# A change to a kernel

A Trainium2 kernel in raw Bass. Each change is traced through the code before it is run; then its result is given, and at the end why.

## The inputs

From the reference program:

~~~python
kernel_name = 'mk_decoder_preln_d1_seqx_r4_0c82c5'
~~~

The reference program's inputs, by name, type and shape:

~~~text
x: float32 [16, 128, 256]
ctx_1024: float32 [16, 128, 256]
mask_1x1xSxS2_bk0: bool [1, 1, 128, 128]
L0_attn_W_Q: float32 [16, 64, 256]
L0_attn_b_Q: float32 [16, 64]
L0_attn_W_K: float32 [16, 64, 256]
L0_attn_b_K: float32 [16, 64]
L0_attn_W_V: float32 [16, 64, 256]
L0_attn_b_V: float32 [16, 64]
L0_attn_W_O: float32 [16, 256, 64]
L0_attn_b_O: float32 [256]
L0_xattn_Wq: float32 [256, 256]
L0_xattn_bq: float32 [256]
L0_xattn_Wk: float32 [256, 256]
L0_xattn_bk: float32 [256]
L0_xattn_Wv: float32 [256, 256]
L0_xattn_bv: float32 [256]
L0_xattn_Wo: float32 [256, 256]
L0_xattn_bo: float32 [256]
L0_ffn_gate_w: float32 [8, 256]
L0_ffn_gate_b: float32 [8]
L0_ffn_rms_w: float32 [8]
L0_ffn_w1: float32 [8, 256, 512]
L0_ffn_b1: float32 [8, 512]
L0_ffn_w2: float32 [8, 512, 256]
L0_ffn_b2: float32 [8, 256]
~~~

## The kernel

This version passes the check below. Parts that the changes do not touch are left out, as marked.

~~~python
# ... lines 1 to 5 stand in the diff
F32R = mybir.dt.float32r
U8 = mybir.dt.uint8
ALU = mybir.AluOpType
ACT = mybir.ActivationFunctionType
AX = mybir.AxisListType
P = 128
D = 256
KD = D // P
GROUPS = 4
TILES = 4
GT = TILES * P
QUADS = 16
PERIOD = QUADS
HEADS = 16
DH1, DH2 = 64, 16
# ... lines 21 to 33 stand in the diff
def nth(count, ph, g, i):
# ... lines 35 to 42 stand in the diff
SLOT_F2 = Count(2, (16, 16, 0))
SLOT_F4 = Count(4, (16, 16, 0))
QK = Count(0, (16, 4, 0))
QK_F1 = Count(1, (16, 4, 0))
KHALF = Count(0, (8, 0, 0))
VJ = Count(0, (16, 2, 0))
VJ_F1 = Count(1, (16, 2, 0))
OPROJ = Count(2, (8, 2, 0))
GRP = Count(0, (1, 1, 1))
GRP_F1 = Count(1, (1, 1, 1))
CTX = Count(0, (0, 1, 0))
MSTEP = Count(0, (0, 0, MCH))
MSTEP_F2 = Count(2, (0, 0, MCH))
MSTEP_F4 = Count(4, (0, 0, MCH))
def xte(ph, g, k):
    return (g if ph == 1 else g + GROUPS if ph == 2 else 0) * KD + k + 1
def xpe(ph, g, i):
# ... lines 60 to 65 stand in the diff
        def sb(name, shape, dt):
            return ctx.enter_context(nc.sbuf_tensor(name, shape, dt))
        def bank(name):
            return ctx.enter_context(nc.psum_tensor(name, [P, 512], F32))
        def sem(name):
            return ctx.enter_context(nc.semaphore(name))
        arena = sb("arena", [P, MCH * 2 * PIECE], F32R)
        work = (N1 + N2) * 2 * PIECE
        def piece(i, lo, k, a, b):
            at = i * 2 * PIECE + lo * PIECE + k * 256
            return arena[:, at + a:at + b]
        def region(cols):
# ... lines 78 to 80 left out
            return arena[:, at:at + cols]
        V = region(4096).rearrange("p (r t h s c) -> p r t h s c", r=2, t=TILES, h=4, s=2)
        K = region(4096).rearrange("p (r s b h c) -> p r s b h c", r=2, s=2, b=TILES, h=2)
# ... lines 84 to 91 stand in the diff
        QS = arena[0:96, 12288:16384].rearrange("p (r u t) -> p r u t", r=2, u=4)
        PT = sb("PT", [P, 2, 2, 512], F32R)
        XT = sb("XT", [P, 2, KD, GT], F32R)
        CT = [sb("CT", [P, 2, KD, GT], F32R)[:, :, :, :],
              arena[:, KEYS + 2048:KEYS + 4096].rearrange("p (s k t) -> p s k t", s=2, k=KD)]
        XA = arena[:, 8192:10240].rearrange("p (s k t) -> p s k t", s=2, k=KD)
        gate = sb("gate", [P, KD, 2, EXPERTS], F32R)
        probs = sb("probs", [P, 4, 512], F32)
        xs = sb("xs", [P, GROUPS * TILES, D], F32)
        xn = sb("xn", [P, TILES, D], F32)
# ... lines 102 to 107 stand in the diff
        b2sum = sb("b2sum", [P, D], F32)
        gst = sb("gst", [P, KD * EXPERTS], F32)
        msk = sb("msk", [P, P], U8)
# ... lines 111 to 118 left out
        ve = sb("ve", [P, TILES], F32)
        rstd = sb("rstd", [P, TILES], F32)
        lg = sb("lg", [P, 5, TILES * EXPERTS], F32)
# ... lines 122 to 127 stand in the diff
        stage = nc.dram_tensor("stage", (2, 2, 2, P, GT), F32, kind="Internal").ap()
        A0, A1, S0, S1, T, O, Y0, Y1 = (bank(n) for n in ("A0", "A1", "S0", "S1", "T", "O", "Y0", "Y1"))
        S, Y = (S0, S1), (Y0, Y1)
        H = (A0, A1, S0, S1)
# ... lines 132 to 141 left out
        w_in = [sem(f"w_in{i}") for i in range(4)]
# ... lines 143 to 146 left out
        w_split = sem("w_split")
        k_half = sem("k_half")
        w_low = sem("w_low")
# ... lines 150 to 152 left out
        e_hi = sem("e_hi")
        e_split = sem("e_split")
# ... lines 155 to 159 left out
        pt_ps = sem("pt_ps")
        pt_hi = sem("pt_hi")
        pt_lo = sem("pt_lo")
        pv_ps = sem("pv_ps")
        o_part = sem("o_part")
        o_sum = sem("o_sum")
        o_hi = sem("o_hi")
        o_lo = sem("o_lo")
        v_zero = sem("v_zero")
        oproj = sem("oproj")
# ... lines 170 to 173 left out
        v_hi = sem("v_hi")
        v_lo = sem("v_lo")
# ... lines 176 to 182 left out
        c_lo = sem("c_lo")
# ... lines 184 to 208 left out
        kq_first = sem("kq_first")
# ... lines 210 to 218 left out
        SKIP = 4
# ... lines 220 to 236 left out
        def opening(g):
            return isinstance(g, int) and g == 0
# ... lines 239 to 244 left out
        def steps(name, ph, g, v, lag=0):
# ... lines 246 to 300 left out
            if name == "aggr":
                second = ph == 1 and isinstance(g, int) and g == 1
# ... lines 303 to 319 left out
        def run(order, does, ph, g, earlier, slots=PERIOD, later=()):
# ... lines 321 to 349 left out
        MIXED = (7, 11)
        FIRST_EXPERTS = (4, 5, 6, 7, 12, 13)
        LEAD = len(FIRST_EXPERTS)
# ... lines 353 to 360 stand in the diff
        def v2_raw(g, job):
            return bank1(g, 4 + job)[:, :].rearrange("p (u h c) -> p u h c", h=2, c=DH2)
        def w_order(i):
# ... lines 364 to 366 left out
        def weight_ready(eng, j):
            i = WEIGHTS[j]
            if i in BY_DVE:
                eng.wait_ge(w_split, BY_DVE.index(i) + 1)
            else:
                eng.wait_ge(w_low, BY_POOL.index(i) + 1)
# ... lines 373 to 377 left out
        WEIGHTS = [i for g in range(2) for n in range(PERIOD) for i in weight_slots(g, n)]
        LOW_BY_DVE = {(0, 1): (1,), (0, 4): (0, 2), (0, 7): (4,), (0, 12): (8,), (1, 0): (12,), (1, 5): (16,)}
        BY_DVE = [i for slot in LOW_BY_DVE.values() for i in slot]
        BY_POOL = [i for i in WEIGHTS if i not in BY_DVE]
# ... lines 382 to 449 left out
        def _(sp):
            def tokens(g):
                sp.dma_start(xs[:, TILES * g:TILES * (g + 1), :], x[g]).then_inc(x_in, 16)
# ... lines 453 to 455 left out
            for t in range(2):
                sp.dma_start(xs[:, t:t + 1, :], x[0][:, t:t + 1, :]).then_inc(x_tile[t], 16)
            for i in range(4):
                sp.dma_start(wst[:, i, :], pieces[w_piece(i)]).then_inc(w_in[i], 16)
            for j in range(4, N1 + N2):
                weight_ready(sp, j - 4)
                sp.dma_start(wst[:, j % 4, :], pieces[w_piece(j)]).then_inc(w_in[j % 4], 16)
                if 6 <= j < 5 + GROUPS:
                    tokens(j - 5)
                if j == 10:
# ... lines 466 to 476 stand in the diff
                        sp.wait_ge(oproj, nth(OPROJ, 0, GROUPS - 1, CHUNKS1 - 1))
                    else:
                        sp.wait_ge(k_zero, 2)
                        sp.wait_ge(qk_ps, nth(QK, 0, GROUPS - 1, 15))
                else:
                    sp.wait_ge(scores_ps, nth(SLOT, 1, g, 8 * r + 7 - QUADS))
            def stage_keys(g, r):
                sp.wait_ge(qk_lo, nth(QK_F1, 1, g, CROSS.index((r, 1))))
                if g > 0:
                    sp.wait_ge(kq_in[r], KQ_IN * g)
                for s in range(2):
                    sp.dma_start(stage[r, 0, s], KP[:, r, s, :].bitcast(F32)).then_inc(k_staged[r], 16)
            def stage_queries(g, r):
                sp.wait_ge(qk_lo, nth(QK_F1, 1, g, CROSS.index((r, 0))))
                if g > 0:
                    sp.wait_ge(kq_in[r], KQ_IN * g)
# ... lines 493 to 499 stand in the diff
                    stack_free(g, r)
                sp.wait_ge(k_staged[r], STAGED * (g + 1))
                for i, s in enumerate((0, 1, 0)):
                    for h in range(2):
                        sp.dma_start(KS[32 * i + 16 * h:32 * i + 16 * h + 16, r, us, h, :].bitcast(F32),
# ... lines 505 to 511 stand in the diff
                    sp.dma_start(QS[32 * i:32 * i + 32, r, us, :].bitcast(F32),
                                 stage[r, 1, s].rearrange("(u d) t -> d u t", d=32)[:, us, :]
                                 ).then_inc(kq_in[r], 16)
# ... lines 515 to 529 stand in the diff
                    context(g + 1)
                if g == 0:
# ... lines 532 to 541 left out
                    stack_queries(0, 1)
                else:
# ... lines 544 to 551 stand in the diff
                    sp.wait_ge(fin, 2 * g + j + 1)
                    sp.dma_start(out[g][:, 2 * j:2 * j + 2, :], yo[:, 2 * j:2 * j + 2, :]).then_inc(out_dma, 16)
            sp.wait_ge(out_dma, GROUPS * 32)
        @block.tensor
        def _(pe):
            def three(acc, lhs, rhs, first=True, last=True, shared=False):
                for i, (a, b) in enumerate(((0, 0), (0, 1), (1, 0))):
                    mm = pe.matmul(acc, lhs[a], rhs[b], start=first and i == 0,
                                   stop=last and i == 2, skip_group_check=shared)
                return mm
# ... lines 562 to 566 left out
            def bank_free(g, i):
                if g > 0 and i == 0:
                    pe.wait_ge(v_lo, nth(VJ_F1, 1, g - 1, g == 1))
                elif g == 0 and i == 0:
                    pe.wait_ge(v_lo, nth(VJ_F1, 0, GROUPS - 1, 15))
# ... lines 572 to 578 left out
            def project_qk(ph, g, job, halves):
# ... lines 580 to 599 left out
                for k in halves:
                    if ph == 0 and opening(g) and job == 0:
                        tokens_done(ph, g, k)
                    mm = three(bank[:, :], [piece(i, s, k, col, col + P) for s in (0, 1)],
# ... lines 604 to 606 left out
            def project_v(ph, g, job, halves):
                if ph == 0:
                    if opening(g) and job == 2:
                        pe.wait_ge(v_lo, nth(VJ_F1, ph, g, 0))
                    elif not (opening(g) and job < 4):
                        pe.wait_ge(v_lo, nth(VJ_F1, ph, g, job - 1))
# ... lines 613 to 618 left out
                else:
                    if 0 in halves:
                        bank_free(g, 4 + job)
                    pe.wait_ge(c_lo, nth(CTX, 1, g, 0))
# ... lines 623 to 625 left out
                for t, acc in tiles:
                    for k in range(KD):
                        mm = three(acc,
                                   [src[:, s, k, t * P:(t + 1) * P] for s in (0, 1)],
                                   [piece(i, s, k, 0, D) for s in (0, 1)],
                                   k == 0, k == KD - 1)
                if 1 in halves:
                    mm.then_inc(v_ps, 1)
            def scores(ph, g, n):
                c = n // 2
# ... lines 636 to 643 stand in the diff
                pe.wait_ge(exped, nth(SLOT_F2, ph, g, n - 2))
                if ph == 1:
                    pe.sem_inc(pe_gate, 1)
                    pe.matmul(S[n % 2][:, :].rearrange("p (u c) -> p u c", u=4), identr[:, :],
# ... lines 648 to 661 stand in the diff
            def transpose_probs(ph, g, n):
                pe.wait_ge(normed, nth(SLOT, ph, g, n))
                pe.wait_ge(pt_lo, nth(SLOT_F1, ph, g, n - 1))
                for u in range(4):
                    mm = pe.transpose(T[:, u * P:(u + 1) * P], probs[:, n % 4, u * P:(u + 1) * P],
                                      ident[:, :])
                mm.then_inc(pt_ps, 1)
# ... lines 669 to 676 stand in the diff
                        pe.wait_ge(v_lo, nth(VJ_F1, ph, g, 4 * cp + 2 * (n % 2) + 1))
                    for u in range(4):
                        b, h = 2 * (n % 2) + u // 2, u % 2
                        v4 = V[:, cp % 2, b, 2 * (c % 2) + h, :, :]
                        pe.matmul(O[:, u * P:(u + 1) * P], v4.rearrange("p s c -> p (s c)"),
                                  PT[:, n % 2, 0, u * P:(u + 1) * P], start=True, stop=False,
                                  skip_group_check=True)
                        mm = pe.matmul(O[0:DH1, u * P:(u + 1) * P], v4[:, 0, :],
# ... lines 685 to 698 stand in the diff
                if ph == 0:
                    pe.wait_ge(o_lo, nth(SPLIT_F2, ph, g, 2 * c + tiles[0] // 2))
                    i, k = 4 * (c // 2) + 3, c % 2
                else:
                    pe.wait_ge(o_lo, nth(SPLIT_F2, ph, g, c))
                    i, k = N1 + 3, c
# ... lines 705 to 709 left out
                for t in tiles:
                    mm = three(Y[t // 2][:, (t % 2) * D:(t % 2 + 1) * D],
# ... lines 712 to 714 left out
                if tiles[-1] == TILES - 1:
                    mm.then_inc(oproj, 1)
            def transpose_tokens(ph, g, banks, free, halves=range(KD)):
# ... lines 718 to 720 left out
                for k in halves:
                    if free[k]:
                        pe.wait_ge(*free[k])
                    for t in range(TILES):
# ... lines 725 to 729 left out
                        mm = pe.transpose(banks[k][:, t * P:(t + 1) * P], xn[:, t, k * P:(k + 1) * P],
                                          ident[:, :])
                    mm.then_inc(xt_ps, 1)
            def transpose_part(ph, g, i):
# ... lines 734 to 736 left out
                for j in range(2):
                    t, k = i // 2 * 2 + j, i % 2
                    mm = pe.transpose(A1[:, D + j * P:D + (j + 1) * P], xn[:, t, k * P:(k + 1) * P],
# ... lines 740 to 753 left out
            def sum_b2(ph, g, n):
                if ph == 0 and opening(g) and n == 8:
                    pe.wait_ge(b2_split, 2)
                    for i in range(2):
                        mm = pe.matmul(Y0[:, 0:D], ones[0:EXPERTS, :], b2half[:, i, :], start=i == 0, stop=i == 1)
# ... lines 759 to 762 left out
            def up(g, m):
# ... lines 764 to 767 left out
                for k in range(KD):
                    mm = three(H[m % 4][:, :], [arena[:, m * 2 * PIECE + s * PIECE + k * P:
# ... lines 770 to 773 left out
            def down(g, m):
# ... lines 775 to 777 left out
                for t in range(TILES):
                    mm = three(Y[t // 2][:, (t % 2) * D:(t % 2 + 1) * D],
# ... lines 780 to 785 left out
            def logits(g):
                pe.wait_ge(xt_lo, xte(2, g, KD - 1))
                for t in range(TILES):
                    for i, (k, s) in enumerate(((0, 0), (0, 1), (1, 0), (1, 1))):
                        mm = pe.matmul(T[:, t * 2 * EXPERTS:(t + 1) * 2 * EXPERTS],
# ... lines 791 to 811 left out
            def experts(g):
                first = isinstance(g, int) and g == 0
                last = isinstance(g, int) and g == GROUPS - 1
                lag = 4 if first else 2
                for m in range(5 if first else 0, MCH + lag):
                    if m == MCH - 1 and not last:
                        transpose_tokens(2, g + 1, (T, O), ((lg_v, g * LGV + 1), None))
                    if m < MCH:
                        up(g, m)
                    if m == 1 and not first:
                        logits(g)
                    if m == 5 and first:
                        down(g, 0)
                    if m >= lag:
                        down(g, m - lag)
# ... lines 827 to 831 left out
        def _(act):
# ... lines 833 to 862 left out
            def qk_evac(ph, g, job):
# ... lines 864 to 875 left out
                if not is_k:
                    col = (BQ1 if ph == 0 else BQ2) + c
                    last = act.activation(Q[:, c % 2, 0, :], bank[:, :], ACT.Identity,
                                          bias=bias[:, col:col + 1])
# ... lines 880 to 887 left out
                else:
                    last = act.activation(KP[:, c, 0, :], bank[:, :], ACT.Identity,
                                          bias=bias[:, BK2 + c:BK2 + c + 1])
                last.then_inc(qk_hi, 1)
            def v_evac(ph, g, job):
                act.wait_ge(v_ps, nth(VJ, ph, g, 3 if ph == 0 and opening(g) and job == 2 else job))
                if ph == 0:
                    cp, t = job // 4, job % 4
                    if t == 0 and (cp > 1 or not opening(g)):
                        act.wait_ge(pv_ps, nth(SLOT_F2, ph, g, 4 * (cp - 1) - 1))
# ... lines 898 to 943 stand in the diff
                if ph == 2 and n == 14:
                    for m in GELU_AHEAD:
# ... lines 946 to 953 stand in the diff
                if ph == 0:
                    if opening(g) and n == 15:
                        act.activation(gate[:, :, 0, :], gst[:, :].rearrange("p (k e) -> p k e", k=KD),
                                       ACT.Copy).then_inc(g_hi, 1)
            attentions(act, ACT_ORDER, {
                "exp": exp_probs, "probs": probs_hi, "out": out_first, "qk": qk_evac, "v": v_evac,
# ... lines 960 to 962 left out
            def experts(g):
                last = isinstance(g, int) and g == GROUPS - 1
                for m in range(MCH):
                    if not (isinstance(g, int) and g == 0 and m in GELU_AHEAD):
                        hidden(g, m)
                    act.wait_ge(act_done, nth(MSTEP_F4, 2, g, m))
                    act.wait_ge(f2_ps, nth(MSTEP_F2, 2, g, m - 2))
                    act.activation(PT[:, m % 2, 0, :], probs[:, m % 4, :], ACT.Copy).then_inc(h_hi, 1)
                    if isinstance(g, int) and g == 0 and m + LEAD < MCH:
                        expert_hi(m + LEAD)
                    if m == 12:
                        act.wait_ge(lg_v, g * LGV + 8)
                        act.activation(lg[:, 4, :], lg[:, 3, :], ACT.Exp, scale=2.0).then_inc(lg_exp, 1)
                if not last:
                    tokens_hi(2, g + 1, (T, O))
# ... lines 978 to 982 left out
        def _(dve):
            def sub_lo(out_, src, hi, sem_):
                dve.tensor_tensor(out_, src, hi.bitcast(F32), ALU.subtract).then_inc(sem_, 1)
# ... lines 986 to 1014 left out
            def tokens_lo(ph, g, banks, halves=range(KD)):
                for k in halves:
                    dve.wait_ge(xt_hi, xte(ph, g, k))
                    to = tokens_t(ph, g)
                    last = dve.tensor_tensor(to[:, 1, k, :], banks[k][:, :], to[:, 0, k, :].bitcast(F32),
                                             ALU.subtract)
                    last.then_inc(xt_lo, 1)
            def part_lo(ph, g, i):
                cols, k, to = slice(i // 2 * D, i // 2 * D + D), i % 2, tokens_t(ph, g)
# ... lines 1024 to 1033 left out
            def qk_low(ph, g, job):
# ... lines 1035 to 1042 left out
                if not is_k:
                    col = (BQ1 if ph == 0 else BQ2) + c
                    last = dve.scalar_tensor_tensor(Q[:, c % 2, 1, :], bank[:, :], bias[:, col:col + 1],
                                                    Q[:, c % 2, 0, :].bitcast(F32), ALU.add, ALU.subtract)
                elif ph == 0:
                    for h in range(2):
# ... lines 1049 to 1051 left out
                        last = dve.scalar_tensor_tensor(
                            K[rows_, c % 2, 1, :, h, :],
                            bank[rows_, :].rearrange("p (b c) -> p b c", b=TILES),
                            bias[rows_, BK1 + c:BK1 + c + 1],
                            K[rows_, c % 2, 0, :, h, :].bitcast(F32), ALU.add, ALU.subtract)
                else:
                    last = dve.scalar_tensor_tensor(KP[:, c, 1, :], bank[:, :], bias[:, BK2 + c:BK2 + c + 1],
# ... lines 1059 to 1071 stand in the diff
                dve.tensor_scalar(dropped[:, :], msk[:, :], 0.0, MASKED, ALU.is_equal, ALU.mult)
                dve.tensor_copy(identr[:, :], ident[:, :]).then_inc(ready_v, 1)
            dve.memset(mhalf[:, :], -0.5).then_inc(ready_v, 1)
            def row_max(ph, g, n):
                dve.wait_ge(scores_ps, nth(SLOT, ph, g, n))
                s3 = S[n % 2][:, :].rearrange("p (u c) -> p u c", u=4)
                dve.tensor_reduce(nm[:, n % 4, :], s3, axis=AX.X, op=ALU.max, negate=True
                                  ).then_inc(maxed, 1)
            def row_inverse(ph, g, n):
# ... lines 1081 to 1088 stand in the diff
                    dve.wait_ge(o_part, nth(PART, ph, g, n))
                    dve.wait_ge(o_lo, nth(SPLIT_F2, ph, g, n - 2))
                    o4 = O[0:DH1, :].rearrange("p (b h c) -> p b h c", b=2, h=2)
                    p4 = opart[DH1:P, :].rearrange("p (b h c) -> p b h c", b=2, h=2)
                    for h in range(2):
                        last = dve.scalar_tensor_tensor(
                            oraw[h * DH1:(h + 1) * DH1, n % 2, 0:256].rearrange("p (b c) -> p b c", b=2),
# ... lines 1096 to 1106 stand in the diff
                if ph == 0:
                    dve.wait_ge(x_biased, g + 1)
                for j in halves:
                    at = g * TILES + 2 * j
                    dst = xs[:, bass.ds(at, 2), :] if not isinstance(at, int) else xs[:, at:at + 2, :]
                    last = dve.tensor_tensor(dst, Y[j][:, :].rearrange("p (t d) -> p t d", t=2), dst,
# ... lines 1113 to 1131 left out
            def hidden_lo(g, m):
                dve.wait_ge(h_hi, nth(MSTEP, 2, g, m))
                sub_lo(PT[:, m % 2, 1, :], probs[:, m % 4, :], PT[:, m % 2, 0, :], h_lo)
# ... lines 1135 to 1141 stand in the diff
                    expert_lo(FIRST_EXPERTS.index(n))
                if ph == 2 and n == 17:
                    for m in LOW_AHEAD:
# ... lines 1145 to 1217 left out
            def gate_bias(g, t):
# ... lines 1219 to 1222 left out
                last = dve.scalar_tensor_tensor(tokens(g, t), b2sum[:, :], gs[:, 7, t:t + 1], tokens(g, t),
# ... lines 1224 to 1226 left out
            def finish(g):
                dve.wait_ge(x_gated, g + 1)
                for j in range(2):
# ... lines 1230 to 1235 left out
                    for t in (2 * j, 2 * j + 1):
                        last = dve.scalar_tensor_tensor(yo[:, t, :], Y[j][:, (t % 2) * D:(t % 2 + 1) * D],
# ... lines 1238 to 1241 left out
            def experts(g):
                last = isinstance(g, int) and g == GROUPS - 1
                for m in range(MCH):
                    if not (isinstance(g, int) and g == 0 and m in LOW_AHEAD):
                        hidden_lo(g, m)
                    if isinstance(g, int) and g == 0 and m + LEAD < MCH:
                        expert_lo(m + LEAD)
                    if 4 <= m <= 11:
                        gating(g, m - 4)
                    if 14 <= m <= 18:
                        gating(g, m - 6)
                    if m >= MCH - TILES:
                        gate_bias(g, m - MCH + TILES)
                    if not last:
                        if 20 <= m < 24:
                            if m == 20:
                                dve.wait_ge(x_ready, nth(GRP, 0, g + 1, 0))
                                dve.sem_inc(dve_gate, 1)
                            ln_stats(2, g + 1, m - 20)
                        if m == 24:
                            ln_finish(2, g + 1)
                        if m == 26:
                            ln_apply(2, g + 1, range(TILES))
                if not last:
                    tokens_lo(2, g + 1, (T, O))
                finish(g)
# ... lines 1268 to 1272 left out
        def _(pool):
# ... lines 1274 to 1288 left out
            def weight_low(i):
# ... lines 1290 to 1292 left out
                pool.tensor_tensor(arena[:, at + PIECE:at + 2 * PIECE], raw,
                                   arena[:, at:at + PIECE].bitcast(F32), ALU.subtract).then_inc(w_low, 1)
# ... lines 1295 to 1299 left out
            def normalise(ph, g, n):
                pool.wait_ge(inverted, nth(SLOT, ph, g, n))
# ... lines 1302 to 1304 left out
            def out_split(ph, g, n):
                if ph == 0:
                    return n, AT[:, n // 2 % 2, :, (n % 2) * 256:(n % 2 + 1) * 256], oraw[:, n % 2, 0:256]
                return n // 8, AT[:, n // 8, :, :], oraw[:, n // 8, :]
# ... lines 1309 to 1315 stand in the diff
                    pool.tensor_copy(to[:, 0, :], raw).then_inc(o_hi, 1)
            def out_low(ph, g, n):
                if ph == 0 or n % 8 == 7:
                    i, to, raw = out_split(ph, g, n)
                    pool.wait_ge(o_hi, nth(SPLIT, ph, g, i))
                    pool.tensor_tensor(to[:, 1, :], raw, to[:, 0, :].bitcast(F32),
                                       ALU.subtract).then_inc(o_lo, 1)
# ... lines 1323 to 1335 left out
            def split_context(ph, g, to, part):
                k = part % 2
                raw, hi, lo = (craw[:, k * GT:(k + 1) * GT], CT[to % 2][:, 0, k, :],
                               CT[to % 2][:, 1, k, :])
                if part == 0:
                    pool.wait_ge(c_in, nth(CTX, 1, to, 0) * 16)
                    if to == 0:
                        pool.wait_ge(qk_ps, nth(QK, 0, GROUPS - 2, 15))
                        pool.wait_ge(v_ps, nth(VJ, 0, GROUPS - 2, 15))
                    if to == 1:
                        pool.wait_ge(scores_ps, nth(SLOT, 0, GROUPS - 1, QUADS - 1))
                    if to > 1:
                        pool.wait_ge(qk_ps, nth(QK, 1, to - 2, 3))
                        pool.wait_ge(v_ps, nth(VJ, 1, to - 2, 1))
# ... lines 1350 to 1354 left out
                if part == 2:
                    pool.wait_ge(c_hi, nth(CTX, 1, to, 0))
                rest = pool.tensor_tensor(lo, raw, hi.bitcast(F32), ALU.subtract)
                if part == 3:
                    rest.then_inc(c_lo, 1)
            def blank_keys(half):
                if half == 0:
                    pool.wait_ge(oproj, nth(OPROJ, 0, GROUPS - 1, 5))
                    pool.wait_ge(qk_ps, nth(QK, 1, 0, 2))
# ... lines 1364 to 1383 stand in the diff
                    for i in weight_slots(g, n - 1):
                        if i in BY_POOL:
                            if i == 5:
# ... lines 1387 to 1408 left out
def kernel(**inputs):
    import numpy as np
    import concourse.bacc as bacc
    from concourse.bass_utils import run_bass_kernel_spmd as run
    f = {k: np.asarray(v) for k, v in inputs.items()}
    def halves(w):
        n = w.shape[1] // 256
        return w.reshape(2, P, n, 256).transpose(2, 1, 0, 3).reshape(n, P, PIECE)
# ... lines 1417 to 1432 stand in the diff
    x = f["x"].reshape(GROUPS, TILES, P, D).transpose(0, 2, 1, 3)
    ctxT = f["ctx_1024"].reshape(GROUPS, GT, KD, P).transpose(0, 3, 2, 1)
    mask = f["mask_1x1xSxS2_bk0"].reshape(P, P)
# ... lines 1436 to 1447 left out
~~~

## The check

Each version is built for the chip and then run in the instruction-level simulator with its race detector on. The run must end, and the outputs must be finite and agree with the reference within bounds. A version can fail by a data race, a semaphore race, a deadlock, NaN or inf, wrong values, a read of memory that it has not written, or a refusal by the build. The simulator fills memory that was never written with NaN and refuses most reads of bytes that still belong to an earlier tile.

## Change 1, to the kernel above

~~~diff
--- before.py
+++ after.py
@@ -1,5 +1,6 @@
 from collections import namedtuple
 from contextlib import ExitStack
+import itertools
 import concourse.bass as bass
 from concourse import mybir
 F32 = mybir.dt.float32
@@ -21,13 +22,14 @@
 CHUNKS1 = HEADS * DH1 // P
 EXPERTS, HID = 8, 512
 MCH = EXPERTS * HID // P
+EARLY = 9
 PIECE = 512
 N1, N2 = 16, 4
 LN_EPS = 1e-5
 F32_EPS = 1.1920928955078125e-07
 MASKED = -2.0 ** 60
 BQ1, BK1, BV1 = 0, 8, 16
-BQ2, BV2, B1 = 32, 34, 42
+BQ2, BV2, B1 = 32, 34, 36
 BK2 = B1 + MCH
 NBIAS = BK2 + 2
 Count = namedtuple("Count", "credit per")
@@ -35,8 +37,8 @@
     return count.credit + GROUPS * sum(count.per[:ph]) + g * count.per[ph] + i + 1
 SLOT = Count(0, (16, 16, 0))
 SLOT_F1 = Count(1, (16, 16, 0))
-OUT = Count(0, (16, 8, 0))
-OUT_F1 = Count(1, (16, 8, 0))
+OUT = Count(0, (16, 2, 0))
+OUT_F1 = Count(1, (16, 2, 0))
 PART = Count(0, (16, 0, 0))
 SPLIT = Count(0, (16, 2, 0))
 SPLIT_F2 = Count(2, (16, 2, 0))
@@ -60,6 +62,8 @@
     return (g - 1 if ph == 0 else GROUPS - 1) * 4 + i + 1
 LNST = Count(0, (TILES, TILES, TILES))
 KQ_IN = 9 * 16
+KQ_FIRST = 18 * 16
+PAIRS_FIRST = 2
 STAGED = 2 * 16
 def build(nc, x, ctxT, mask, pieces, gateT, biases, rows, out):
     with ExitStack() as ctx:
@@ -84,8 +88,6 @@
         Q = region(2048).rearrange("p (r s c) -> p r s c", r=2, s=2)
         AT = region(2048).rearrange("p (r s c) -> p r s c", r=2, s=2)
         assert work == MCH * 2 * PIECE
-        V2 = [arena[:, at:at + 4096].rearrange("p (s t u c) -> p s t u c", s=2, t=TILES, u=8)
-              for at in (0, (N1 + N2) * 2 * PIECE)]
         KEYS = (N1 + N2) * 2 * PIECE + 4096
         KP = arena[:, KEYS:KEYS + 2048].rearrange("p (r s c) -> p r s c", r=2, s=2)
         KS = arena[0:96, 4096:12288].rearrange("p (r u h t) -> p r u h t", r=2, u=4, h=2)
@@ -102,6 +104,7 @@
         craw = sb("craw", [P, KD * GT], F32)
         yo = craw[:, :].rearrange("p (t d) -> p t d", t=TILES)
         wst = sb("wst", [P, 4, PIECE], F32)
+        V2 = wst[:, :, :].rearrange("p t (u c) -> p t u c", u=8)
         ident = sb("ident", [P, P], F32)
         bias = sb("bias", [P, NBIAS], F32)
         rowc = sb("rowc", [P, 2 * D + 2 * EXPERTS], F32)
@@ -122,6 +125,7 @@
         gs = sb("gs", [P, 8, TILES], F32)
         oraw = sb("oraw", [P, 2, 512], F32)
         opart = sb("opart", [P, 512], F32)
+        early = (craw[:, 0:PIECE], craw[:, PIECE:2 * PIECE], opart[:, :])
         b2raw = sb("b2raw", [EXPERTS, D], F32)
         b2half = sb("b2half", [EXPERTS, 2, D], F32R)
         ones = sb("ones", [P, P], F32R)
@@ -353,8 +357,10 @@
         UP_AHEAD = {11: (0,), 12: (1,), 13: (2,), 14: (3,), 16: (4,)}
         GELU_AHEAD = (0, 1)
         LOW_AHEAD = (0, 1)
-        def v2(g, lo, job):
-            return V2[g % 2][:, lo, 2 * job:2 * job + 2, :, :].rearrange(
+        def raw_expert(m):
+            return early[m % 3] if m < EARLY else wst[:, m % 4, :]
+        def v2(job):
+            return V2[:, 2 * job:2 * job + 2, :, :].rearrange(
                 "p t u (h c) -> p (t u) h c", h=4)[:, :, 0:4:3, :]
         def bank1(g, i):
             return (A0, A1)[(i + (g == 0)) % 2]
@@ -466,11 +472,15 @@
                     context(0)
             def experts(g):
                 for j in range(4):
-                    if isinstance(g, int):
-                        weight_ready(sp, N1 + N2 - 4 + j)
-                    else:
-                        sp.wait_ge(e_split, g * 4 + j - 3)
-                    sp.dma_start(wst[:, j, :], pieces[N1 + N2 + g * 4 + j]).then_inc(w_in[j], 16)
+                    m = 4 * g + j
+                    if isinstance(g, int) and m == EARLY:
+                        sp.wait_ge(pv_ps, nth(SLOT_F2, 1, GROUPS - 1, QUADS - 1))
+                    if not isinstance(g, int) or m >= EARLY:
+                        sp.wait_ge(e_split, m - 3)
+                    elif m >= 3:
+                        sp.wait_ge(e_split, m - 2)
+                    sp.dma_start(raw_expert(m) if isinstance(g, int) else wst[:, j, :],
+                                 pieces[N1 + N2 + m]).then_inc(w_in[j], 16)
             def stack_free(g, r):
                 if opening(g):
                     if r:
@@ -493,7 +503,7 @@
                 for s in range(2):
                     sp.dma_start(stage[r, 1, s], Q[:, r, s, :].bitcast(F32)).then_inc(q_staged[r], 16)
             def stack_keys(g, r):
-                us = slice(g == r == 0, 4)
+                us = slice(PAIRS_FIRST if g == r == 0 else 0, 4)
                 if g == 0 and r == 1:
                     sp.wait_ge(k_zero, 4)
                 else:
@@ -505,7 +515,7 @@
                                      stage[r, 0, s].rearrange("(u h d) t -> h d u t", h=2, d=DH2)[h][:, us, :]
                                      ).then_inc(kq_in[r], 16)
             def stack_queries(g, r):
-                us = slice(g == r == 0, 4)
+                us = slice(PAIRS_FIRST if g == r == 0 else 0, 4)
                 stack_free(g, r)
                 sp.wait_ge(q_staged[r], STAGED * (g + 1))
                 for i, s in enumerate((0, 0, 1)):
@@ -515,15 +525,16 @@
             def first_keys():
                 for i, s in ((0, 0), (2, 0), (1, 1)):
                     sp.wait_ge((qk_hi, qk_lo)[s], nth((QK, QK_F1)[s], 1, 0, 0))
-                    for h in range(2):
-                        at, to = 16 * h, 32 * i + 16 * h
-                        sp.dma_start(KS[to:to + 16, 0, 0, h, :].bitcast(F32),
+                    for u, h in itertools.product(range(PAIRS_FIRST), range(2)):
+                        at, to = 32 * u + 16 * h, 32 * i + 16 * h
+                        sp.dma_start(KS[to:to + 16, 0, u, h, :].bitcast(F32),
                                      KP[at:at + 16, 0, s, :].bitcast(F32)).then_inc(kq_first, 16)
             def first_queries():
                 for i, s in ((0, 0), (1, 0), (2, 1)):
                     sp.wait_ge((qk_hi, qk_lo)[s], nth((QK, QK_F1)[s], 1, 0, 1))
-                    sp.dma_start(QS[32 * i:32 * i + 32, 0, 0, :].bitcast(F32),
-                                 Q[0:32, 0, s, :].bitcast(F32)).then_inc(kq_first, 16)
+                    for u in range(PAIRS_FIRST):
+                        sp.dma_start(QS[32 * i:32 * i + 32, 0, u, :].bitcast(F32),
+                                     Q[32 * u:32 * u + 32, 0, s, :].bitcast(F32)).then_inc(kq_first, 16)
             for g in range(GROUPS):
                 if g + 1 < GROUPS:
                     sp.wait_ge(c_lo, nth(CTX, 1, g, 0))
@@ -544,8 +555,10 @@
                     for r, is_key in CROSS:
                         (stage_keys if is_key else stage_queries)(g, r)
                         (stack_keys if is_key else stack_queries)(g, r)
-            experts(0)
-            with sp.Fori(1, MCH // 4) as g:
+            sp.wait_ge(c_lo, nth(CTX, 1, GROUPS - 1, 0))
+            for g in range(4):
+                experts(g)
+            with sp.Fori(4, MCH // 4) as g:
                 experts(g)
             for g in range(GROUPS):
                 for j in range(2):
@@ -636,8 +649,8 @@
                 if ph == 0 and n % 2 == 0:
                     pe.wait_ge(qk_lo, nth(QK_F1, ph, g, 2 * c + 1))
                 if ph == 1 and g == 0 and n == 0:
-                    pe.wait_ge(kq_first, KQ_IN)
-                elif ph == 1 and n % 8 == (2 if g == 0 and n < 8 else 0):
+                    pe.wait_ge(kq_first, KQ_FIRST)
+                elif ph == 1 and n % 8 == (4 if g == 0 and n < 8 else 0):
                     pe.wait_ge(kq_in[n // 8], KQ_IN * (g + 1))
                 if ph == 1 and n == 0 and opening(g):
                     pe.wait_ge(ready_v, 2)
@@ -648,14 +661,14 @@
                               dropped[:, :].unsqueeze(1).to_broadcast([P, 4, P]),
                               start=True, stop=True, skip_group_check=True)
                 for j in range(2):
-                    b = 2 * (n % 2) + j
+                    b = 2 * (n % 2) + j if ph == 0 else n % 4
                     acc, at = S[n % 2][:, 256 * j:256 * (j + 1)], slice(b * P, (b + 1) * P)
                     if ph == 0:
                         r = c % 2
                         mm = three(acc, [Q[:, r, s, at] for s in (0, 1)],
                                    [K[:, r, s, b, :, :].rearrange("p h c -> p (h c)") for s in (0, 1)])
                     else:
-                        r, u = c // 4, c % 4
+                        r, u = n // 8, n % 8 // 4 * 2 + j
                         mm = pe.matmul(acc.rearrange("p (h c) -> p h c", h=2), QS[:, r, u, at],
                                        KS[:, r, u, :, at], start=False, stop=True, skip_group_check=True)
                 mm.then_inc(scores_ps, 1)
@@ -669,8 +682,8 @@
             def probs_v(ph, g, n):
                 c = n // 2
                 pe.wait_ge(pt_lo, nth(SLOT_F1, ph, g, n))
-                if ph == 0 or n % 2 == 0:
-                    pe.wait_ge(o_sum, nth(OUT_F1, ph, g, (n if ph == 0 else n // 2) - 1))
+                if ph == 0 or n % 8 == 0:
+                    pe.wait_ge(o_sum, nth(OUT_F1, ph, g, (n if ph == 0 else n // 8) - 1))
                 if ph == 0:
                     cp = c // 2
                     if n % 4 < 2:
@@ -685,14 +698,14 @@
                                        PT[:, n % 2, 1, u * P:(u + 1) * P], start=False, stop=True,
                                        skip_group_check=True)
                 else:
-                    if n < 2:
-                        pe.wait_ge(v_lo, nth(VJ_F1, ph, g, n))
+                    if n in (0, 2):
+                        pe.wait_ge(v_lo, nth(VJ_F1, ph, g, n // 2))
+                    r, i, b = n // 8, n % 8 // 4, n % 4
                     for u in range(4):
-                        b, h = 2 * (n % 2) + u // 2, u % 2
-                        mm = three(O[0:32, b * P:(b + 1) * P],
-                                   [V2[g % 2][:, s, b, c, 32 * h:32 * h + 32] for s in (0, 1)],
-                                   [PT[:, n % 2, s, u * P:(u + 1) * P] for s in (0, 1)],
-                                   h == 0, h == 1)
+                        mm = pe.matmul(O[32 * u:32 * u + 32, b * P:(b + 1) * P],
+                                       V2[:, b, 4 * r + u, 32 * i:32 * i + 32],
+                                       probs[:, n % 4, u * P:(u + 1) * P],
+                                       start=i == b == 0, stop=i == 1, skip_group_check=True)
                 mm.then_inc(pv_ps, 1)
             def project_out(ph, g, c, tiles):
                 chunks = CHUNKS1 if ph == 0 else 2
@@ -898,46 +911,49 @@
                     act.activation(V[:, cp % 2, t, :, 0, :], acc_v(g, job).rearrange("p (h c) -> p h c", h=4),
                                    ACT.Copy).then_inc(v_hi, 1)
                 else:
-                    if g < 2:
-                        act.wait_ge(v_zero, 4 + 4 * g)
+                    if g == 0:
+                        act.wait_ge(v_zero, 1)
                     else:
-                        act.wait_ge(pv_ps, nth(SLOT_F2, ph, g - 2, QUADS - 1))
-                    act.activation(v2(g, 0, job), v2_raw(g, job), ACT.Copy).then_inc(v_hi, 1)
+                        act.wait_ge(pv_ps, nth(SLOT_F2, ph, g - 1, QUADS - 3 + 2 * job))
+                    act.activation(v2(job), v2_raw(g, job), ACT.Copy).then_inc(v_lo, 1)
             def xt_evac(ph, g, k):
                 tokens_hi(ph, g, (A1, A0), (k,))
             def exp_probs(ph, g, n):
                 act.wait_ge(maxed, nth(SLOT, ph, g, n))
-                act.wait_ge(pt_ps, nth(SLOT_F4, ph, g, n - 4))
+                if ph == 0:
+                    act.wait_ge(pt_ps, nth(SLOT_F4, ph, g, n - 4))
+                else:
+                    act.wait_ge(pv_ps, nth(SLOT_F2, ph, g, n - 4))
                 for u in range(4):
                     last = act.activation(probs[:, n % 4, u * P:(u + 1) * P],
                                           S[n % 2][:, u * P:(u + 1) * P], ACT.Exp,
                                           bias=nm[:, n % 4, u:u + 1], accum_out=rsum[:, n % 4, u:u + 1])
                 last.then_inc(exped, 1)
             def probs_hi(ph, g, n):
+                if ph == 1 and n % 2 == 0:
+                    return
                 act.wait_ge(pt_ps, nth(SLOT_F4, ph, g, n))
-                act.wait_ge(pv_ps, nth(SLOT_F2, ph, g, n - 2))
-                act.activation(PT[:, n % 2, 0, :], T[:, :], ACT.Copy).then_inc(pt_hi, 1)
+                if ph == 0:
+                    act.wait_ge(pv_ps, nth(SLOT_F2, ph, g, n - 2))
+                    act.activation(PT[:, n % 2, 0, :], T[:, :], ACT.Copy).then_inc(pt_hi, 1)
+                else:
+                    act.activation(probs[:, n % 4, :], T[:, :], ACT.Copy).then_inc(pt_lo, 1)
             def out_first(ph, g, n):
-                c = n // 2
                 if ph == 0:
                     act.wait_ge(pv_ps, nth(SLOT_F2, ph, g, n))
                     act.activation(opart[DH1:P, :], O[DH1:P, :], ACT.Copy).then_inc(o_part, 1)
-                elif n % 4 == 3:
-                    r, at = c // 4, 32 * (c % 4)
-                    act.wait_ge(pv_ps, nth(SLOT_F2, ph, g, n))
-                    act.wait_ge(o_lo, nth(SPLIT_F2, ph, g, r - 2))
-                    act.activation(oraw[at:at + 32, r, :], O[0:32, :], ACT.Identity,
-                                   bias=bias[0:32, BV2 + c:BV2 + c + 1]).then_inc(o_sum, 1)
             def bias_sum(ph, g):
                 act.wait_ge(b2_ps, 1)
                 act.activation(b2sum[:, :], Y0[:, 0:D], ACT.Copy).then_inc(b2_sum, 1)
             def expert_hi(m):
                 at = m * 2 * PIECE
                 act.wait_ge(w_in[m % 4], 16 * ((N1 + N2 + m) // 4 + 1))
-                act.activation(arena[:, at:at + PIECE], wst[:, m % 4, :], ACT.Copy).then_inc(e_hi, 1)
+                act.activation(arena[:, at:at + PIECE], raw_expert(m), ACT.Copy).then_inc(e_hi, 1)
             def hidden(g, m):
                 act.wait_ge(f1_ps, nth(MSTEP, 2, g, m))
                 act.wait_ge(h_lo, nth(MSTEP_F4, 2, g, m - 4))
+                if isinstance(g, int) and g == 0 and m < 4:
+                    act.wait_ge(pv_ps, nth(SLOT_F2, 1, GROUPS - 1, QUADS - 4 + m))
                 act.activation(probs[:, m % 4, :], H[m % 4][:, :], ACT.Gelu,
                                bias=bias[:, B1 + m:B1 + m + 1]).then_inc(act_done, 1)
             def weights(ph, g, n):
@@ -946,8 +962,6 @@
                         hidden(0, m)
                 if ph == 2 and n in FIRST_EXPERTS:
                     m = FIRST_EXPERTS.index(n)
-                    if m == 0:
-                        act.wait_ge(pv_ps, nth(SLOT_F2, 1, GROUPS - 2, QUADS - 1))
                     if m == 4:
                         act.wait_ge(scores_ps, nth(SLOT, 1, GROUPS - 1, QUADS - 1))
                     expert_hi(m)
@@ -1059,13 +1073,11 @@
                                                     KP[:, c, 0, :].bitcast(F32), ALU.add, ALU.subtract)
                 last.then_inc(qk_lo, 1)
             def v_low(ph, g, job):
-                dve.wait_ge(v_hi, nth(VJ, ph, g, 3 if ph == 0 and opening(g) and job == 2 else job))
-                if ph == 0:
+                if ph == 0:
+                    dve.wait_ge(v_hi, nth(VJ, ph, g, 3 if opening(g) and job == 2 else job))
                     r, t = job // 4 % 2, job % 4
                     sub_lo(V[:, r, t, :, 1, :], acc_v(g, job).rearrange("p (h c) -> p h c", h=4),
                            V[:, r, t, :, 0, :], v_lo)
-                else:
-                    sub_lo(v2(g, 1, job), v2_raw(g, job), v2(g, 0, job), v_lo)
             def constants():
                 dve.wait_ge(b_in, 64)
                 dve.wait_ge(ready, 2)
@@ -1081,8 +1093,12 @@
                 dve.wait_ge(exped, nth(SLOT_F2, ph, g, n))
                 dve.reciprocal(rinv[:, n % 4, :], rsum[:, n % 4, :]).then_inc(inverted, 1)
             def probs_low(ph, g, n):
-                dve.wait_ge(pt_hi, nth(SLOT, ph, g, n))
-                sub_lo(PT[:, n % 2, 1, :], T[:, :], PT[:, n % 2, 0, :], pt_lo)
+                if ph == 0:
+                    dve.wait_ge(pt_hi, nth(SLOT, ph, g, n))
+                    sub_lo(PT[:, n % 2, 1, :], T[:, :], PT[:, n % 2, 0, :], pt_lo)
+                elif n % 2 == 0:
+                    dve.wait_ge(pt_ps, nth(SLOT_F4, ph, g, n))
+                    dve.tensor_copy(probs[:, n % 4, :], T[:, :]).then_inc(pt_lo, 1)
             def out_sum(ph, g, n):
                 c = n // 2
                 if ph == 0:
@@ -1096,11 +1112,11 @@
                             o4[:, :, h, :], bias[0:DH1, BV1 + 2 * c + h:BV1 + 2 * c + h + 1],
                             p4[:, :, h, :], ALU.add, ALU.add)
                     last.then_inc(o_sum, 1)
-                elif n % 4 == 1:
-                    r, at = c // 4, 32 * (c % 4)
+                elif n % 8 == 7:
+                    r = n // 8
                     dve.wait_ge(pv_ps, nth(SLOT_F2, ph, g, n))
                     dve.wait_ge(o_lo, nth(SPLIT_F2, ph, g, r - 2))
-                    dve.tensor_scalar(oraw[at:at + 32, r, :], O[0:32, :], bias[0:32, BV2 + c:BV2 + c + 1],
+                    dve.tensor_scalar(oraw[:, r, :], O[:, :], bias[:, BV2 + r:BV2 + r + 1],
                                       None, ALU.add).then_inc(o_sum, 1)
             def add_residual(ph, g, halves):
                 dve.wait_ge(oproj, nth(OPROJ, ph, g, OPROJ.per[ph] - 1))
@@ -1135,7 +1151,7 @@
             def expert_lo(m):
                 at = m * 2 * PIECE
                 dve.wait_ge(e_hi, m + 1)
-                sub_lo(arena[:, at + PIECE:at + 2 * PIECE], wst[:, m % 4, :], arena[:, at:at + PIECE],
+                sub_lo(arena[:, at + PIECE:at + 2 * PIECE], raw_expert(m), arena[:, at:at + PIECE],
                        e_split)
             def weights(ph, g, n):
                 if ph == 2 and n in FIRST_EXPERTS:
@@ -1309,7 +1325,7 @@
             def out_hi(ph, g, n):
                 if ph == 0 or n % 8 == 7:
                     i, to, raw = out_split(ph, g, n)
-                    pool.wait_ge(o_sum, nth(OUT_F1, ph, g, n if ph == 0 else n // 2))
+                    pool.wait_ge(o_sum, nth(OUT_F1, ph, g, n if ph == 0 else n // 8))
                     if ph == 1 or n % 2 == 0:
                         pool.wait_ge(oproj, nth(OPROJ, ph, g, (n // 2 if ph == 0 else i) - 2))
                     pool.sem_inc(pool_gate, 1)
@@ -1364,20 +1380,16 @@
                 at = 8192 + 2048 * half
                 pool.memset(arena[:, at:at + 2048].bitcast(F32), 0.0).then_inc(k_zero, 1)
             def once(ph, g, n):
-                if ph == 1 and opening(g) and n - SKIP in (0, 1):
-                    pool.wait_ge(oproj, nth(OPROJ, 0, GROUPS - 1, 1))
-                    at = (n - SKIP) * 2048
-                    pool.memset(arena[:, at:at + 2048].bitcast(F32), 0.0).then_inc(v_zero, 2)
+                if (ph, g, n) == (0, 2, 2):
+                    pool.wait_ge(w_low, len(BY_POOL))
+                    pool.wait_ge(w_split, len(BY_DVE))
+                    pool.memset(wst[:, :, :], 0.0).then_inc(v_zero, 1)
                 if ph == 1 and opening(g) and n == SCORES[1]:
                     blank_keys(1)
                 if ph == 1 and opening(g) and n - SKIP in (2, 3):
                     pool.wait_ge(oproj, nth(OPROJ, 0, GROUPS - 1, 3))
                     at = 4096 + 2048 * (n - SKIP - 2)
                     pool.memset(arena[:, at:at + 2048].bitcast(F32), 0.0).then_inc(k_zero, 1)
-                if ph == 1 and g == 1 and n in (0, 2, 4, 6):
-                    pool.wait_ge(pv_ps, nth(SLOT_F2, 0, GROUPS - 1, QUADS - 1))
-                    at = (N1 + N2) * 2 * PIECE + n * 512
-                    pool.memset(arena[:, at:at + 1024].bitcast(F32), 0.0).then_inc(v_zero, 1)
                 if ph == 0:
                     if g == GROUPS - 1 and 5 <= n < 9:
                         split_context(0, g, 0, n - 5)
@@ -1417,16 +1429,18 @@
     wq, wk, wv = (halves(f["L0_attn_W_" + c].reshape(HEADS * DH1, D).T) for c in "QKV")
     wo = f["L0_attn_W_O"].transpose(0, 2, 1).reshape(4, 2, P, D).transpose(0, 2, 1, 3).reshape(4, P, PIECE)
     first = np.stack([wq, wk, wv, wo], axis=1).reshape(N1, P, PIECE)
-    second = np.concatenate([halves(f["L0_xattn_W" + c].T) for c in "qkvo"])
+    by_pair = np.arange(D).reshape(2, 2, 2, 2, DH2).transpose(0, 3, 1, 2, 4).reshape(D)
+    second = np.concatenate([halves(w.T) for w in (f["L0_xattn_Wq"][by_pair], f["L0_xattn_Wk"][by_pair],
+                                                   f["L0_xattn_Wv"], f["L0_xattn_Wo"])])
     w1 = f["L0_ffn_w1"].transpose(1, 0, 2).reshape(KD, P, MCH, P).transpose(2, 1, 0, 3).reshape(MCH, P, 256)
     w2 = f["L0_ffn_w2"].reshape(MCH, P, D)
     pieces = np.concatenate([first, second, np.concatenate([w1, w2], axis=2)])
     bv1 = np.concatenate([f["L0_attn_b_V"].reshape(HEADS, DH1).T] * 2)
     biases = np.concatenate(
         [f["L0_attn_b_Q"].reshape(8, P).T, f["L0_attn_b_K"].reshape(8, P).T, bv1]
-        + [f["L0_xattn_bq"].reshape(2, P).T]
-        + [np.tile(f["L0_xattn_bv"].reshape(8, 32).T, (4, 1))] + [f["L0_ffn_b1"].reshape(MCH, P).T]
-        + [f["L0_xattn_bk"].reshape(2, P).T], axis=1)
+        + [f["L0_xattn_bq"][by_pair].reshape(2, P).T]
+        + [f["L0_xattn_bv"].reshape(2, P).T] + [f["L0_ffn_b1"].reshape(MCH, P).T]
+        + [f["L0_xattn_bk"][by_pair].reshape(2, P).T], axis=1)
     rows = np.concatenate([f["L0_attn_b_O"], f["L0_xattn_bo"], f["L0_ffn_gate_b"], f["L0_ffn_rms_w"],
                            f["L0_ffn_b2"].reshape(-1)]).reshape(1, -1)
     gateT = f["L0_ffn_gate_w"].T.reshape(KD, P, EXPERTS).transpose(1, 0, 2).reshape(P, KD * EXPERTS)
~~~

### Trace

1. Hunks in order.
- Import, `EARLY = 9`, `B1` 42→36; `OUT` per 8→2.
- `KQ_FIRST`, `PAIRS_FIRST`; old arena `V2` removed, new `V2` over `wst`; `early` over `craw` and `opart`; `raw_expert`, `v2(job)`.
- SP: `experts`, `stack_*`, `first_*`, the final expert loops.
- PE: `scores` waits and indices; `probs_v` becomes four matmuls from `probs` into four quadrants of O.
- ACT: `v_evac`, `exp_probs`, `probs_hi`, `out_first`, `expert_hi`, `hidden`; one wait in `weights` removed.
- DVE: `v_low`, `probs_low`, `out_sum`, `expert_lo`. Pool: `out_hi`, `once`.
- Host: `by_pair` permutation of Wq, Wk, bq, bk; bv laid out as 2 columns.

2. Bias columns. The concatenation gives 8+8+16=32, then bq 2 (32,33), bv 2 (34,35), b1 32 (36..67), bk 2 (68,69). `BQ2, BV2, B1 = 32, 34, 36` and `BK2 = B1 + MCH` = 68 agree.

3. Head arithmetic. `scores` at n = 8r+4i+b uses pair 2i+j, and block h of `acc` lands in S column block u = 2j+h. `by_pair` orders rows r,i,j,h,d, so stored pair 2i+j, head h is natural offset 128r+64j+32h+16i: natural pair 4r+u, head i. `probs_v` takes `V2[:, b, 4 * r + u, 32 * i:32 * i + 32]`. The `0:4:3` write puts head 0 in columns 0..15 and head 1 in 48..63, so i=0 gives [V0, 0] and i=1 gives [0, V1]. Output row 32u+16i+d of r is natural D order, which matches bv's `reshape(2, P).T`. Trip n=13 (r=1, i=1, b=1) follows the same formula.

4. PSUM flags in O: does `start=i == b == 0` lose a sum? At n=0 each u clears its own quadrant over the bank. At n=1..3 start is off and the bits are clear, so each matmul overwrites. At n=4..7 the bits are set, so each adds. The Trainium skill's PSUM page says clearing is per bank × written quadrant, and M=32 stays inside one. At n=8 the sequence repeats after `o_sum`.

5. O reuse. `n % 8 == 0` waits `nth(OUT_F1, 1, g, n//8 - 1)`: n=0 waits for the last earlier sum, n=8 for r=0. `out_sum` at n=7 and 15 waits pv_ps(n) and reads all of O. Nothing else reads O in this phase. Pool's `out_hi` waits index n//8. The `o_lo` index r-2 at g=0 is phase 0's split 14 or 15, the same `oraw` slot.

6. T and probs. PE transposes n after `pt_lo` of n-1; evacuation n follows `pt_ps` n, on DVE for even n and ACT for odd. Can two engines increment `pt_lo` in either order? Evacuation n+1 needs transpose n+1, which waited for `pt_lo` n, so the increments are a chain. The in-place write to `probs[:, n % 4]` follows the transpose that read it. `exp_probs(n)` waits pv_ps(n-4), after the matmul that read the slot; for g=0, n=0..3 that is phase 0's slots 12..15. `hidden(0, m<4)` waits pv_ps of 12+m, which frees probs[m].

7. V2 reuse. Job 0 writes t=0,1, last read at n=13; job 1 writes t=2,3, last at n=15. `QUADS - 3 + 2 * job` is 13 and 15. PE waits `v_lo` at n=0 and 2, before b=0 and b=2. `v_lo` moves from DVE to ACT: PE's first phase 1 bank use waits phase 0's last `v_lo`, so the increments stay ordered.

8. Zeros in V2. The memset at (0, 2, 2) waits all `w_low` and `w_split`, so every piece in `wst` has been consumed; the low halves follow the high ones. `v_evac` at g=0 waits `v_zero` 1. Does the slot occur on Pool, with its own `w_low` work already issued? `WEIGHTS` covers g in range(2) only, and g==3 is compared as an integer in phase 0. The dispatcher is left out, so this is likely, not shown.

9. Early expert loads. m=0,1,2 fill the two craw halves and opart; m=3 waits `e_split` 1; m=8 waits 6, so expert 5, the same buffer's user, is split. m=9 waits the final pv_ps, then uses `wst` slot 1; m=13 waits 10, so expert 9 is done; the loop's m=16 waits 13. Is craw free? `c_lo` of the last context closes it. For opart, Pool's phase 0 `out_hi` waited all its `o_sum` before reaching that split. Removing `weight_ready` for pieces 16..19: Pool's memset waited for those lows, and `c_lo` comes later on the same engine, so `w_in` waits are ordered. `w_in` targets, 16*((20+m)//4+1), give 96 at m=0, after five earlier loads on each.

10. Removed ACT wait on pv_ps of group 2. It protected the old arena V2. Columns 0..4096 now hold only phase 0 pieces 0..3, read by PE long before ACT's phase 1 work, which depends on later PE results. Expert 4's `scores_ps` wait remains for KS.

11. First keys. DMAs: keys 3×2×2=12, queries 3×2=6, total 18 as `KQ_FIRST`. n=0..3 use u=0,1 of r=0; n=4 waits `kq_in[0]`, whose remaining u=2,3 arrive by 9 DMAs. KS u=1 is columns 5120..6144, in the same zeroed chunk as u=0; QS u=1 is 12800..13312, inside piece 12, as u=0 is.

12. Legality. `wst` and `probs` are both F32; outputs start at partitions 0, 32, 64, 96, allowed column tiles; DVE reads one PSUM tensor; Pool touches SBUF only. Each output is 128 columns inside one bank.

13. Could the tighter waits deadlock? `v_evac(g, 1)` needs pv_ps(g-1, 15), for which ACT must already have issued `probs_hi(g-1, 15)`. `hidden(0, 1)` at slot 14 needs pv_ps of 13, hence ACT's odd evacuation 13. `exp_probs(n)` needs pv_ps(n-4), hence PE's issue before `scores(n+2)` blocks. `ACT_ORDER` and PE's order are left out, so no cycle can be shown. `UP_AHEAD` puts `up` into S0 and S1 at slots 13 and 14, which suggests that the last exps are finished about then and pv follows closely. The waits therefore look placed for that skew.

14. Forecast. No printed line shows a fault. The riskiest new access is ACT's single-buffered write of V2, closed against PE by `nth(SLOT_F2, ph, g - 1, QUADS - 3 + 2 * job)`; the remaining doubt is a hang from the unseen issue order. A pass is expected.

Verdict before the run: it passes the check (chance of passing: 70 in 100).

### Result

The version passed the check. It also gave the right result on a Trainium2 chip.

## Why change 1 passed

A near version read memory that it had not written, or went out of bounds:

~~~text
RuntimeError: Attempt to read data for sbuf tensor arena32 (id: 6) accessed memory that's potentially conflicting with
  - arena (line 70, 
~~~

From that version to this one (the hunks that bear on the fault; 7 others are left out):

~~~diff
--- before.py
+++ after.py
@@ -73,8 +74,4 @@
         def sem(name):
             return ctx.enter_context(nc.semaphore(name))
-        def plain(name, shape):
-            with nc.sbuf_tensor(name, shape, F32) as view:
-                return view
-        arena32 = plain("arena32", [P, MCH * 2 * PIECE])
         arena = sb("arena", [P, MCH * 2 * PIECE], F32R)
         work = (N1 + N2) * 2 * PIECE
@@ -92,11 +89,8 @@
         AT = region(2048).rearrange("p (r s c) -> p r s c", r=2, s=2)
         assert work == MCH * 2 * PIECE
-        V2 = [arena32[:, at:at + 2048].rearrange("p (t u c) -> p t u c", t=TILES, u=8)
-              for at in (0, (N1 + N2) * 2 * PIECE)]
         KEYS = (N1 + N2) * 2 * PIECE + 4096
         KP = arena[:, KEYS:KEYS + 2048].rearrange("p (r s c) -> p r s c", r=2, s=2)
         KS = arena[0:96, 4096:12288].rearrange("p (r u h t) -> p r u h t", r=2, u=4, h=2)
         QS = arena[0:96, 12288:16384].rearrange("p (r u t) -> p r u t", r=2, u=4)
-        PT32 = plain("PT32", [P, 2, 2, 512])
         PT = sb("PT", [P, 2, 2, 512], F32R)
         XT = sb("XT", [P, 2, KD, GT], F32R)
@@ -111,4 +105,5 @@
         yo = craw[:, :].rearrange("p (t d) -> p t d", t=TILES)
         wst = sb("wst", [P, 4, PIECE], F32)
+        V2 = wst[:, :, :].rearrange("p t (u c) -> p t u c", u=8)
         ident = sb("ident", [P, P], F32)
         bias = sb("bias", [P, NBIAS], F32)
@@ -362,6 +358,8 @@
         GELU_AHEAD = (0, 1)
         LOW_AHEAD = (0, 1)
-        def v2(g, job):
-            return V2[g % 2][:, 2 * job:2 * job + 2, :, :].rearrange(
+        def raw_expert(m):
+            return early[m % 3] if m < EARLY else wst[:, m % 4, :]
+        def v2(job):
+            return V2[:, 2 * job:2 * job + 2, :, :].rearrange(
                 "p t u (h c) -> p (t u) h c", h=4)[:, :, 0:4:3, :]
         def bank1(g, i):
@@ -700,7 +704,7 @@
                     for u in range(4):
                         mm = pe.matmul(O[32 * u:32 * u + 32, b * P:(b + 1) * P],
-                                       V2[g % 2][:, b, 4 * r + u, 32 * i:32 * i + 32],
-                                       PT32[:, n % 2, 0, u * P:(u + 1) * P],
-                                       start=i == 0, stop=i == 1, skip_group_check=True)
+                                       V2[:, b, 4 * r + u, 32 * i:32 * i + 32],
+                                       probs[:, n % 4, u * P:(u + 1) * P],
+                                       start=i == b == 0, stop=i == 1, skip_group_check=True)
                 mm.then_inc(pv_ps, 1)
             def project_out(ph, g, c, tiles):
@@ -908,14 +912,17 @@
                                    ACT.Copy).then_inc(v_hi, 1)
                 else:
-                    if g < 2:
-                        act.wait_ge(v_zero, 2 + 2 * g)
+                    if g == 0:
+                        act.wait_ge(v_zero, 1)
                     else:
-                        act.wait_ge(pv_ps, nth(SLOT_F2, ph, g - 2, QUADS - 1))
-                    act.activation(v2(g, job), v2_raw(g, job), ACT.Copy).then_inc(v_lo, 1)
+                        act.wait_ge(pv_ps, nth(SLOT_F2, ph, g - 1, QUADS - 3 + 2 * job))
+                    act.activation(v2(job), v2_raw(g, job), ACT.Copy).then_inc(v_lo, 1)
             def xt_evac(ph, g, k):
                 tokens_hi(ph, g, (A1, A0), (k,))
             def exp_probs(ph, g, n):
                 act.wait_ge(maxed, nth(SLOT, ph, g, n))
-                act.wait_ge(pt_ps, nth(SLOT_F4, ph, g, n - 4))
+                if ph == 0:
+                    act.wait_ge(pt_ps, nth(SLOT_F4, ph, g, n - 4))
+                else:
+                    act.wait_ge(pv_ps, nth(SLOT_F2, ph, g, n - 4))
                 for u in range(4):
                     last = act.activation(probs[:, n % 4, u * P:(u + 1) * P],
@@ -927,9 +934,9 @@
                     return
                 act.wait_ge(pt_ps, nth(SLOT_F4, ph, g, n))
-                act.wait_ge(pv_ps, nth(SLOT_F2, ph, g, n - 2))
-                if ph == 0:
+                if ph == 0:
+                    act.wait_ge(pv_ps, nth(SLOT_F2, ph, g, n - 2))
                     act.activation(PT[:, n % 2, 0, :], T[:, :], ACT.Copy).then_inc(pt_hi, 1)
                 else:
-                    act.activation(PT32[:, n % 2, 0, :], T[:, :], ACT.Copy).then_inc(pt_lo, 1)
+                    act.activation(probs[:, n % 4, :], T[:, :], ACT.Copy).then_inc(pt_lo, 1)
             def out_first(ph, g, n):
                 if ph == 0:
@@ -1092,6 +1099,5 @@
                 elif n % 2 == 0:
                     dve.wait_ge(pt_ps, nth(SLOT_F4, ph, g, n))
-                    dve.wait_ge(pv_ps, nth(SLOT_F2, ph, g, n - 2))
-                    dve.tensor_copy(PT32[:, n % 2, 0, :], T[:, :]).then_inc(pt_lo, 1)
+                    dve.tensor_copy(probs[:, n % 4, :], T[:, :]).then_inc(pt_lo, 1)
             def out_sum(ph, g, n):
                 c = n // 2
@@ -1375,7 +1381,8 @@
                 pool.memset(arena[:, at:at + 2048].bitcast(F32), 0.0).then_inc(k_zero, 1)
             def once(ph, g, n):
-                if ph == 1 and opening(g) and n - SKIP == 0:
-                    pool.wait_ge(oproj, nth(OPROJ, 0, GROUPS - 1, 1))
-                    pool.memset(arena[:, 0:2048].bitcast(F32), 0.0).then_inc(v_zero, 2)
+                if (ph, g, n) == (0, 2, 2):
+                    pool.wait_ge(w_low, len(BY_POOL))
+                    pool.wait_ge(w_split, len(BY_DVE))
+                    pool.memset(wst[:, :, :], 0.0).then_inc(v_zero, 1)
                 if ph == 1 and opening(g) and n == SCORES[1]:
                     blank_keys(1)
@@ -1384,8 +1391,4 @@
                     at = 4096 + 2048 * (n - SKIP - 2)
                     pool.memset(arena[:, at:at + 2048].bitcast(F32), 0.0).then_inc(k_zero, 1)
-                if ph == 1 and g == 1 and n in (0, 2):
-                    pool.wait_ge(pv_ps, nth(SLOT_F2, 0, GROUPS - 1, QUADS - 1))
-                    at = (N1 + N2) * 2 * PIECE + n * 512
-                    pool.memset(arena[:, at:at + 1024].bitcast(F32), 0.0).then_inc(v_zero, 1)
                 if ph == 0:
                     if g == GROUPS - 1 and 5 <= n < 9:
~~~

The riskiest point is the F32 operand of the new matmuls, and who owns its bytes. `V2 = wst[:, :, :].rearrange(...)` is a view of a live F32 tensor, and `probs` is F32 too, so no second handle is needed. `pool.memset(wst[:, :, :], 0.0)` writes the zeros under that same tensor. `nth(SLOT_F2, ph, g - 1, QUADS - 3 + 2 * job)` then holds each rewrite until slot 13 or 15 has been read.

The near version made its F32 view with `plain`, which returns `view` from inside `with nc.sbuf_tensor(...)`. The allocation ends at the return, and `arena` then conflicts with `arena32`. The message names that pair: a read through `arena32` conflicts with `arena`. The reader is likely the PE's `V2[g % 2]` operand, since the message does not name the instruction. The rule comes from the message and the check's text: most reads of bytes must go through the tensor that holds them. `PT32` was made the same way; whether its reads are refused is not shown.

The near version also had `start=i == 0`. By the skill's PSUM page, starts at b=1..3 clear the bank's bits for the quadrant, so i=1 would overwrite b=0..2. `start=i == b == 0` prevents it; that fault is not run.

The trace in hindsight. The forecast was right. Step 12, with `wst` and `probs` both F32, and step 7, with slots 13 and 15, carry it; step 4 closes the flag hazard. Recounted: 12 key and 6 query DMAs make 18; `w_in` reaches 96 after five earlier loads per slot; m=8 waits `e_split` 6 and m=13 waits 10; column bases 32, 34, 36 and 68 agree. Steps 8 and 13 rested on left-out dispatch and order lines, and step 9 partly, on where Pool splits the last context. The pass settles for the simulator that the `v_zero` slot occurs and that the tighter waits do not hang; the chip run gave the right result.

To carry over. When a change needs an existing buffer as another dtype, check that the view comes from a tensor still allocated and that its bytes are written through that tensor. Where several column groups are open at once in one bank and quadrant, check that only the first matmul issued there sets `start`.
